# A change to a kernel

A Trainium2 kernel in raw Bass. Each change is traced through the code before it is run; then its result is given, and at the end why.

## The inputs

From the reference program:

~~~python
kernel_name = 'mk_decoder_postln_d1_seqx_r8_44c269'
~~~

The reference program's inputs, by name, type and shape:

~~~text
x: float32 [32, 64, 256]
ctx_512: float32 [32, 64, 64]
L0_attn_Wq: float32 [192, 256]
L0_attn_Wk: float32 [192, 256]
L0_attn_Wv: float32 [384, 256]
L0_attn_Wa: float32 [6, 256]
L0_attn_Wb: float32 [6, 256]
L0_attn_A_log: float32 [6]
L0_attn_dt_bias: float32 [6]
L0_attn_conv_q_w: float32 [192, 1, 4]
L0_attn_conv_k_w: float32 [192, 1, 4]
L0_attn_conv_v_w: float32 [384, 1, 4]
L0_attn_Wg: float32 [384, 256]
L0_attn_norm_w: float32 [64]
L0_attn_Wo: float32 [256, 384]
L0_xattn_q_norm_w: float32 [256]
L0_xattn_k_norm_w: float32 [64]
L0_xattn_w_out: float32 [256, 256]
L0_ffn_wa: float32 [256, 16]
L0_ffn_rg: float32 [16, 256, 128]
L0_ffn_rgb: float32 [16, 128]
L0_ffn_rw1: float32 [16, 256, 128]
L0_ffn_rb1: float32 [16, 128]
L0_ffn_rw2: float32 [16, 128, 256]
L0_ffn_rb2: float32 [16, 256]
L0_ffn_sg: float32 [2, 256, 128]
L0_ffn_sgb: float32 [2, 128]
L0_ffn_sw1: float32 [2, 256, 128]
L0_ffn_sb1: float32 [2, 128]
L0_ffn_sw2: float32 [2, 128, 256]
L0_ffn_sb2: float32 [2, 256]
~~~

## The kernel

This version passes the check below. Parts that the changes do not touch are left out, as marked.

~~~python
from contextlib import ExitStack
import numpy as np
import concourse.bass as bass
from concourse import mybir
F32 = mybir.dt.float32
BF16 = mybir.dt.bfloat16
U32 = mybir.dt.uint32
ALU = mybir.AluOpType
ACT = mybir.ActivationFunctionType
AXX = mybir.AxisListType.X
B, T, D = 32, 64, 256
NTOK = B * T
P = 128
NT = NTOK // P
KD = D // P
H, DK, DV = 6, 32, 64
HH = H // 2
KR = HH * DK
HV = H * DV
KSZ = 4
GT = 512
NG = NTOK // GT
SPG = GT // P
SEQG = GT // T
NCH = 7
ROWS = [KR] * 4 + [P] * 3
CH0 = [0, KR, 2 * KR, 3 * KR, 4 * KR, 4 * KR + P, 4 * KR + 2 * P]
NCHAN = 4 * KR + 3 * P
NGATE = HV + 2 * H
NH, NKV, HD = 16, 4, 16
CKV = NKV * HD
E, SH, F = 16, 2, 128
NE = E + SH
NSLOT = 48
EW = 2 * KD * F + D
BL = 32
HEAD = 16
NEG = -1e30
C_ID = 0
C_LTRI = C_ID + P
C_TM = C_LTRI + P
C_NEG = C_TM + T
C_CAUS = C_NEG + T
C_HSEL = C_CAUS + T
C_HM = C_HSEL + 32
C_KM = C_HM + HH
C_VM = C_KM + 8
C_COS = C_VM + 32
C_SIN = C_COS + HD
C_IOTA = C_SIN + HD
C_K128 = C_IOTA + NE
C_TILE = C_K128 + NT
C_PRE = C_TILE + NSLOT
C_ONE = C_PRE + P
NCONST = C_ONE + P
def constants():
# ... lines 57 to 74 left out
    c[:, C_COS:C_COS + HD] = np.tile(np.cos(emb), (2, 1))
    c[:, C_SIN:C_SIN + HD] = np.tile(np.sin(emb) * sign, (2, 1))
# ... lines 77 to 82 left out
R_ALOG = 0
R_DT = R_ALOG + H
R_QN = R_DT + H
R_KN = R_QN + D
NROW = R_KN + CKV
W_TAP = 0
W_NORM = W_TAP + NCH * KSZ
W_GB = W_NORM + 1
W_B1 = W_GB + NE
NCOL = W_B1 + NE
def at(count):
    return count + HEAD
def alone(eng):
    eng.nop(nofuse=True)
def over(ap, axis, n):
    ap = ap.unsqueeze(axis)
    shape = list(ap.shape)
    shape[axis] = n
    return ap.to_broadcast(shape)
def build(nc, xt_d, x_d, ctx_d, consts_d, row_d, col_d, wc_d, wg_d, wo_d, wout_d, wa_d, wexp_d, bias_d, out_d):
    with ExitStack() as ctx:
        def sb(name, cols, dt=F32):
            return ctx.enter_context(nc.sbuf_tensor(name, [P, cols], dt))
        engine_sems = {"pe": [], "act": [], "dve": [], "pool": []}
        def counted(engine, name):
            s = ctx.enter_context(nc.semaphore(name))
            engine_sems[engine].append(s)
            return s
        def dma_sem(name):
            return ctx.enter_context(nc.semaphore(name))
        def start_counts(eng, name):
            for s in engine_sems[name]:
                eng.sem_inc(s, HEAD)
        scores_dr = nc.dram_tensor("scores_dr", [NT, P, H * T], F32, kind="Internal").ap()
        attend_dr = nc.dram_tensor("attend_dr", [NT, P, H * T], F32, kind="Internal").ap()
        bias_dr = nc.dram_tensor("bias_dr", [3, E * 2 * F + NE * D], BF16, kind="Internal").ap()
        slots_dr = nc.dram_tensor("slots_dr", [(NSLOT + 4) * P, D], F32, kind="Internal").ap()
        expert_dr = nc.dram_tensor("expert_dr", [NSLOT * P, D], F32, kind="Internal").ap()
        inverse_dr = nc.dram_tensor("inverse_dr", [B, 2, BL, 2, HH * BL], F32, kind="Internal").ap()
        BPC = (E * 2 * F + NE * D) // P
# ... lines 123 to 128 left out
        xT = sb("xT", KD * NTOK)
        xn = sb("xn", NT * D)
        arena = sb("arena", 4 * NTOK)
# ... lines 132 to 144 left out
        krope = sb("krope", NT * CKV)
# ... lines 146 to 151 left out
        ps = ctx.enter_context(nc.psum_tensor("ps", [P, 8, 512], F32))
# ... lines 153 to 160 left out
        def tab(k):
            return small[:, k * NT * H:(k + 1) * NT * H]
        T_G, T_C, T_NK, T_RQ, T_A, T_B = range(6)
# ... lines 164 to 171 left out
        s_blk_in = dma_sem("blocks_in")
        s_inv_out = dma_sem("inverse_out")
        s_out = [dma_sem(f"out_done{u}") for u in range(2)]
        s_unit_in = [dma_sem(f"unit_in{u}") for u in range(2)]
        s_idb = counted("dve", "bf16_masks_ready")
        s_xs = counted("pool", "group_staged")
        s_gmm = counted("pe", "gate_projected")
# ... lines 179 to 199 left out
        BANK = [0, 1, 2, 3, 0, 1, 2]
        taps = colp[:, W_TAP:W_TAP + NCH * KSZ].rearrange("p (j k) -> p j k", k=KSZ)
        def bank_free(j, g):
            return NCH * g + (j - 4 if j >= 4 else min(j + 4, 6 if j < 3 else 3) - NCH if j < 3 else 3 - NCH) + 1
# ... lines 204 to 238 left out
                eng.wait_ge(sem, at(3 + 2 * k))
                eng.tensor_tensor(nb[:, h0:h0 + nh, 0:t, t:BL], nb[:, h0:h0 + nh, 0:t, t:BL], prod,
                                  ALU.subtract).then_inc(sem, 1)
        at_s = xT[:, 0:768].rearrange("p (u h t) -> p u h t", u=2, h=H)
        roff = xT[:, 768:1152].rearrange("p (u h t) -> p u h t", u=2, h=H)
        n32 = xT[:, 1152:1536].rearrange("p (u h t) -> p u h t", u=2, h=H)
        vp = xT[:, 1536:2304].rearrange("p (u h t) -> p u h t", u=2, h=H)
        wsol = xT[:, 2304:3072].rearrange("p (u c) -> p u c", u=2)
        ysb = xT[:, 3072:3840].rearrange("p (u c) -> p u c", u=2)
        og = work[:, 7768:8536].rearrange("p (u c) -> p u c", u=2)
        osq = work[:, 8536:9304].rearrange("p (u c) -> p u c", u=2)
        ogT = work[:, 9304:10072].rearrange("p (u k n) -> p u k n", u=2, k=3)
# ... lines 251 to 268 left out
        s_o = counted("pe", "attended_ready")
# ... lines 270 to 287 left out
        kx = work[:, 0:512].rearrange("p (u c) -> p u c", u=2)
# ... lines 289 to 312 left out
        s_kd = counted("dve", "context_dve_step")
        s_ka = counted("act", "context_act_step")
        s_kp = counted("pool", "rotary_pool_step")
        s_kx = counted("pool", "keys_spread")
        s_qr = counted("pool", "queries_rotated_step")
        s_kqt = counted("pe", "keys_queries_turned")
        s_kqe = counted("act", "keys_queries_turned_in_sbuf")
# ... lines 320 to 332 left out
        s_xr2 = counted("dve", "second_residual_added")
# ... lines 334 to 339 left out
        s_rqd = counted("dve", "query_scale_ready")
# ... lines 341 to 351 left out
        def route(k):
            return arena[:, 3072 + k * NT * E:3072 + (k + 1) * NT * E].rearrange("p (n e) -> p n e", e=E)
# ... lines 354 to 413 left out
        s_sd3 = counted("act", "last_layernorm_deviation_ready")
        s_ri3 = counted("dve", "last_layernorm_scale_ready")
        s_ob = counted("dve", "output_rows_ready")
        UIN = 3
        block = ctx.enter_context(nc.Block())
        @block.sync
        def _(sp):
# ... lines 421 to 469 left out
                    sp.dma_start(inverse_dr[:, r, :, f, :], nb_flat[p0:p0 + 32].rearrange("p (i c) -> p i c", i=BL)
                                 ).then_inc(s_inv_out, 16)
            sp.wait_ge(s_inv_out, 16 * 4)
            with sp.Fori(0, NT // 2) as i:
                for u in range(2):
                    n = 2 * i + u
                    sp.wait_ge(s_o, at(n - 1))
                    sp.dma_start(at_s[:, u].rearrange("p h t -> p (h t)"),
                                 attend_dr[bass.ds(n, 1)].rearrange("n p c -> p (n c)")).then_inc(s_unit_in[u], 16)
                    sp.dma_start(roff[:, u], scores_dr[bass.ds(n, 1)].rearrange("n p (h q t) -> (n p) h q t", h=H, q=2)
                                 [:, :, 1]).then_inc(s_unit_in[u], 16)
                    sp.dma_start(n32[:, u].rearrange("p h t -> p (h t)"),
                                 inverse_dr[bass.ds(2 * n, 2)].rearrange("b r i f c -> (b r i) (f c)")
                                 ).then_inc(s_unit_in[u], 16)
            with sp.Fori(0, NT // 2) as i:
                for u in range(2):
                    n = 2 * i + u
# ... lines 487 to 525 left out
        def _(pe):
# ... lines 527 to 541 left out
                def turn_values(j):
                    pe.wait_ge(s_silu, at(NCH * g + 5 + j))
                    alone(pe)
                    if j == 0:
                        pe.wait_ge(s_n2, at(g))
                        alone(pe)
                    else:
                        pe.wait_ge(s_vev, at(3 * g + j))
                        alone(pe)
                    for m in range(SPG):
                        mm = pe.transpose(ps[:, 6, m * P:(m + 1) * P], vs[:, j, m * P:(m + 1) * P], ident)
                    mm.then_inc(s_vtr, 1)
# ... lines 554 to 581 left out
            with pe.Fori(0, NT // 2) as i:
                for u in range(2):
# ... lines 584 to 589 left out
                    pe.matmul(ps[:, u, 0:H * T], idb[:], over(negb[:, 0:T], 1, H),
                              start=False, stop=True).then_inc(s_dmm, 1)
                    pe.wait_ge(s_kst, at(n + 1))
                    pe.wait_ge(s_kblk, at(n + 1))
# ... lines 594 to 604 left out
            pe.wait_ge(s_pw, at(1))
            pe.wait_ge(s_zero, at(3))
            alone(pe)
            def solve_blocks(i):
                for u in range(2):
                    n = 2 * i + u
                    pe.wait_ge(s_vp, at(n + 1))
                    pe.wait_ge(s_unit_in[u], 16 * UIN * (i + 1))
                    pe.wait_ge(s_xr, at(n - 3))
                    alone(pe)
                    for h in range(H):
                        for q in range(4):
                            r = slice(32 * q, 32 * q + 32)
                            mm = pe.matmul(ps[r, u, h * DV:(h + 1) * DV], n32[r, u, h, :], vp[r, u, h, :],
                                           start=True, stop=True)
                    mm.then_inc(s_w0, 1)
            def couple(i):
                for u in range(2):
                    n = 2 * i + u
                    pe.wait_ge(s_w, at(n + 1))
                    pe.wait_ge(s_y, at(n - 1))
                    alone(pe)
                    for h in range(H):
                        for s in range(2):
                            mm = pe.matmul(ps[64 * s + 32:64 * s + 64, 2 + u, h * DV:(h + 1) * DV],
                                           roff[64 * s:64 * s + 32, u, h, :],
                                           wsol[64 * s:64 * s + 32, u, h * DV:(h + 1) * DV], start=True, stop=True)
                    mm.then_inc(s_y0, 1)
            def correct(i):
                for u in range(2):
                    n = 2 * i + u
                    pe.wait_ge(s_y, at(n + 1))
                    pe.wait_ge(s_w2, at(n - 1))
                    alone(pe)
                    for h in range(H):
                        for s in range(2):
                            r = slice(64 * s + 32, 64 * s + 64)
                            mm = pe.matmul(ps[r, 4 + u, h * DV:(h + 1) * DV], n32[r, u, h, :],
                                           ysb[r, u, h * DV:(h + 1) * DV], start=True, stop=True)
                    mm.then_inc(s_z, 1)
            def attend(i):
                for u in range(2):
                    n = 2 * i + u
                    pe.wait_ge(s_w2, at(n + 1))
                    pe.wait_ge(s_ote, at(n - 1))
                    alone(pe)
                    for h in range(H):
                        for s in range(2):
                            r = slice(64 * s, 64 * s + 64)
                            mm = pe.matmul(ps[r, 6 + u, h * DV:(h + 1) * DV], at_s[r, u, h, :],
                                           wsol[r, u, h * DV:(h + 1) * DV], start=True, stop=True)
                    mm.then_inc(s_o, 1)
            def turn_heads(i):
                for u in range(2):
                    n = 2 * i + u
                    pe.wait_ge(s_og2, at(n + 1))
                    alone(pe)
                    for k in range(3):
                        mm = pe.transpose(ps[:, 6 + u, k * P:(k + 1) * P], og[:, u, k * P:(k + 1) * P], ident)
                    mm.then_inc(s_ot, 1)
            def project(i):
                for u in range(2):
                    n = 2 * i + u
                    pe.wait_ge(s_ote, at(n + 1))
                    alone(pe)
                    for k in range(3):
                        mm = pe.matmul(ps[:, u, 0:D], ogT[:, u, k, :], wo3[:, k, :], start=(k == 0), stop=(k == 2))
                    mm.then_inc(s_xo, 1)
            solve_blocks(0)
            couple(0)
            correct(0)
            attend(0)
            with pe.Fori(0, NT // 2 - 1) as i:
                solve_blocks(i + 1)
                couple(i + 1)
                turn_heads(i)
                correct(i + 1)
                project(i)
                attend(i + 1)
            turn_heads(NT // 2 - 1)
            project(NT // 2 - 1)
            pe.wait_ge(s_xr, at(NT))
            pe.wait_ge(s_og, at(NT))
            pe.wait_ge(s_rqd, at(1))
            alone(pe)
            def turn_keys_queries(i):
                for u in range(2):
                    n = 2 * i + u
                    pe.wait_ge(s_kx, at(n + 1))
                    pe.wait_ge(s_qr, at(3 * n + 3))
                    pe.wait_ge(s_xr2, at(n - 3))
                    alone(pe)
                    for w, src in enumerate((kx, qr)):
                        for f in range(2):
                            c = 2 * P * w + P * f
                            mm = pe.transpose(ps[:, u, c:c + P], src[:, u, f * P:(f + 1) * P], ident)
                    mm.then_inc(s_kqt, 1)
            def score(i):
                for u in range(2):
                    n = 2 * i + u
                    pe.wait_ge(s_kqe, at(n + 1))
                    pe.wait_ge(s_kb, at(n + 1))
                    alone(pe)
                    for f in range(2):
                        pe.wait_ge(s_sub, at(2 * (n - 2) + f + 1))
                        alone(pe)
                        bank = 2 + 2 * u + f
                        pe.matmul(ps[:, bank, :], idb[:], over(causb, 1, 8), start=True, stop=False)
                        for s in range(2):
                            q = slice(64 * s, 64 * s + 64)
                            mm = pe.matmul(ps[q, bank, :], kqT[:, u, 1, f, q], kblk[:, u, f, :, q],
                                           start=False, stop=True)
                        mm.then_inc(s_sc, 1)
            def turn_probabilities(i):
                for u in range(2):
                    n = 2 * i + u
                    for f in range(2):
                        pe.wait_ge(s_pr, at(2 * n + f + 1))
                        pe.wait_ge(s_pte, at(2 * n + f - 1))
                        alone(pe)
                        for c in range(4):
                            mm = pe.transpose(ps[:, 6 + f, c * P:(c + 1) * P],
                                              prob[:, u, f, 2 * c:2 * c + 2, :].rearrange("p h k -> p (h k)"), ident)
                        mm.then_inc(s_pt, 1)
            def attend_softmax(i):
                for u in range(2):
                    n = 2 * i + u
                    pe.wait_ge(s_vb, at(n + 1))
                    alone(pe)
                    for f in range(2):
                        pe.wait_ge(s_pte, at(2 * n + f + 1))
                        alone(pe)
                        for s in range(2):
                            for c in range(4):
                                q = slice(c * P + 64 * s, c * P + 64 * s + 64)
                                mm = pe.matmul(ps[32 * c:32 * c + 32, u, f * P + 64 * s:f * P + 64 * s + 64],
                                               vblk[:, u, s, 2 * f + c // 2, :], probT[:, u, f, q], start=True, stop=True)
                    mm.then_inc(s_pv, 1)
            def project_softmax(i):
                for u in range(2):
                    n = 2 * i + u
                    pe.wait_ge(s_ove, at(n + 1))
                    alone(pe)
                    for k in range(KD):
                        mm = pe.matmul(ps[:, u, D:2 * D], oT[:, u, k, :], wout3[:, k, :], start=(k == 0), stop=(k == KD - 1))
                    mm.then_inc(s_xp, 1)
            turn_keys_queries(0)
            score(0)
            turn_keys_queries(1)
            with pe.Fori(0, NT // 2 - 2) as i:
                score(i + 1)
                turn_probabilities(i)
                attend_softmax(i)
                project_softmax(i)
                turn_keys_queries(i + 2)
            score(NT // 2 - 1)
            turn_probabilities(NT // 2 - 2)
            attend_softmax(NT // 2 - 2)
            project_softmax(NT // 2 - 2)
            turn_probabilities(NT // 2 - 1)
            attend_softmax(NT // 2 - 1)
            project_softmax(NT // 2 - 1)
            pe.wait_ge(s_rw, 48)
            with pe.Fori(0, NT // 2) as i:
                for u in range(2):
                    n = 2 * i + u
                    pe.wait_ge(s_x2, at(n + 1))
                    pe.wait_ge(s_xr2, at(NT))
                    pe.wait_ge(s_x2e, at(n - 1))
                    alone(pe)
# ... lines 775 to 786 left out
            def shared_hidden(g):
                for e in range(SH):
                    if g > 0:
                        pe.wait_ge(s_yy, at(SH * (g - 1) + e + 1))
                    for w in range(2):
                        for c in range(KD):
                            o = w * KD * F + c * F
                            mm = pe.matmul(ps[:, 2 * w + e, :], wsh[:, e, o:o + F], x2T3[:, c, g * GT:(g + 1) * GT],
                                           start=(c == 0), stop=(c == KD - 1))
                    mm.then_inc(s_h, 1)
            def shared_outputs(g):
                pe.wait_ge(s_yy, at(SH * (g + 1)))
                for t in range(SPG):
                    if g > 0:
                        pe.wait_ge(s_ac, at(SPG * (g - 1) + t + 1))
                    o = ps[:, 4 + t, 0:D]
                    for e in range(SH):
                        pe.matmul(o, onesb[0:3, :], brow2[0:3, (E + e) * D:(E + e + 1) * D], start=(e == 0), stop=False)
                    for e in range(SH):
                        mm = pe.matmul(o, ybf[:, e, t * P:(t + 1) * P], wsh[:, e, 2 * KD * F:EW],
                                       start=False, stop=(e == SH - 1))
                    mm.then_inc(s_eot, 1)
# ... lines 809 to 814 left out
            pe.matmul(ps[:, 7, 0:NT * E], consts[:, C_ONE:C_ONE + P], chosen.rearrange("p n e -> p (n e)"),
                      start=True, stop=True).then_inc(s_pre, 1)
            shared_hidden(1)
            pe.wait_ge(s_slots, at(1))
# ... lines 819 to 827 left out
            with pe.Fori(0, NSLOT // W4) as i:
# ... lines 829 to 855 left out
                for v in range(W4):
# ... lines 857 to 861 left out
                    pe.matmul(o, yTb[:, v, :], wres[:, bass.ds(which[v] * EW + 2 * KD * F, D)],
                              start=False, stop=True).then_inc(s_yo, 1)
        @block.scalar
        def _(act):
            start_counts(act, "act")
            act.wait_ge(s_cst, 48)
            with act.Fori(0, NG) as g:
                def first_tap(j):
                    act.wait_ge(s_proj, at(NCH * g + j + 1))
                    act.wait_ge(s_silu, at(bank_free(j, g)))
                    act.activation(ybuf[0:ROWS[j], BANK[j], :], ps[0:ROWS[j], BANK[j], :], ACT.Copy,
                                   scale=taps[0:ROWS[j], j, KSZ - 1:KSZ]).then_inc(s_tap0, 1)
                def silu(j):
                    act.wait_ge(s_conv, at(NCH * g + j + 1))
                    if j < 4:
                        dst = arena[0:KR, bass.ds(g * GT + j * NTOK, GT)]
                    else:
                        dst = vs[:, j - 4, :]
                        act.wait_ge(s_vtr, at(3 * (g - 1) + j - 3))
                    act.activation(dst, ybuf[0:ROWS[j], BANK[j], :], ACT.Silu).then_inc(s_silu, 1)
# ... lines 882 to 893 left out
                act.wait_ge(s_sst, at(g))
                act.activation(ssb, ps[:, 7, :], ACT.Copy).then_inc(s_ssev, 1)
                for j in range(3):
                    act.wait_ge(s_vtr, at(3 * g + j + 1))
                    act.activation(
                        vt[:, bass.ds(SPG * HV * g, SPG * HV)].rearrange("p (m c) -> p m c", m=SPG)[:, :, j * P:(j + 1) * P],
                        ps[:, 6, :].rearrange("p (m c) -> p m c", m=SPG), ACT.Copy).then_inc(s_vev, 1)
            a_t, b_t = tab(T_A), tab(T_B)
            act.wait_ge(s_gd, at(2))
# ... lines 903 to 923 left out
            act.wait_ge(s_kd, at(2))
            act.activation(rk, rk, ACT.Sqrt, bias=eps, scale=1.0 / CKV).then_inc(s_ka, 1)
            act.wait_ge(s_zero, at(3))
            def keep_solves(i):
                for u in range(2):
                    n = 2 * i + u
                    act.wait_ge(s_w0, at(n + 1))
                    act.wait_ge(s_o, at(n - 1))
                    act.activation(wsol[:, u, :], ps[:, u, 0:HV], ACT.Copy).then_inc(s_w, 1)
            def keep_coupling(i):
                for u in range(2):
                    n = 2 * i + u
                    act.wait_ge(s_y0, at(n + 1))
                    act.wait_ge(s_z, at(n - 1))
                    act.activation(ysb[:, u, :], ps[:, 2 + u, 0:HV], ACT.Copy).then_inc(s_y, 1)
            def head_roots(i):
                for u in range(2):
                    n = 2 * i + u
                    act.wait_ge(s_ms, at(n + 1))
                    act.activation(ms[:, u, :], ms[:, u, :], ACT.Sqrt, bias=eps, scale=1.0 / DV).then_inc(s_rms, 1)
            def keep_heads(i):
                for u in range(2):
                    n = 2 * i + u
                    act.wait_ge(s_ot, at(n + 1))
                    act.wait_ge(s_xo, at(n - 1))
                    act.activation(ogT[:, u].rearrange("p k n -> p (k n)"), ps[:, 6 + u, 0:3 * P], ACT.Copy).then_inc(s_ote, 1)
            def deviations(i):
                for u in range(2):
                    n = 2 * i + u
                    act.wait_ge(s_bn, at(2 * n + 2))
                    act.activation(sd[:, u, :], mv[:, u, 1:2], ACT.Sqrt, bias=eps).then_inc(s_sd, 1)
# ... lines 955 to 967 left out
            act.activation(rq_tab, rq_tab, ACT.Sqrt, bias=eps16, scale=float(HD)).then_inc(s_rqa, 1)
            def keep_keys_queries(i):
                for u in range(2):
                    n = 2 * i + u
                    act.wait_ge(s_kqt, at(n + 1))
                    act.wait_ge(s_kb, at(n - 1))
                    act.wait_ge(s_sc, at(2 * (n - 1)))
                    act.activation(kqT[:, u].rearrange("p w f n -> p (w f n)"), ps[:, u, :], ACT.Copy).then_inc(s_kqe, 1)
            def exponentials(i):
                for u in range(2):
                    n = 2 * i + u
                    for f in range(2):
                        act.wait_ge(s_sub, at(2 * n + f + 1))
                        alone(act)
                        act.activation(prob[:, u, f], prob[:, u, f], ACT.Exp,
                                       scale=rq_tab[:, bass.ds(n, 1)]).then_inc(s_exp, 1)
            def keep_probabilities(i):
                for u in range(2):
                    n = 2 * i + u
                    for f in range(2):
                        act.wait_ge(s_pt, at(2 * n + f + 1))
                        act.wait_ge(s_pv, at(n - 1))
                        act.activation(probT[:, u, f, :], ps[:, 6 + f, :], ACT.Copy).then_inc(s_pte, 1)
            def keep_attended(i):
                for u in range(2):
                    n = 2 * i + u
                    act.wait_ge(s_pv, at(n + 1))
                    act.wait_ge(s_xp, at(n - 1))
                    act.activation(oT[:, u].rearrange("p f n -> p (f n)"), ps[:, u, 0:D], ACT.Copy).then_inc(s_ove, 1)
            keep_keys_queries(0)
            exponentials(0)
            keep_keys_queries(1)
            with act.Fori(0, NT // 2 - 2) as i:
                keep_probabilities(i)
                exponentials(i + 1)
                keep_attended(i)
                keep_keys_queries(i + 2)
            keep_probabilities(NT // 2 - 2)
            exponentials(NT // 2 - 1)
            keep_attended(NT // 2 - 2)
# ... lines 1008 to 1011 left out
            with act.Fori(0, NT // 2) as i:
                for u in range(2):
# ... lines 1014 to 1017 left out
                    act.activation(x2Ts[:, u], src, ACT.Copy)
                    act.activation(x2T3[:, :, bass.ds(n * P, P)], src, ACT.Copy).then_inc(s_x2e, 1)
                for u in range(2):
                    n = 2 * i + u
# ... lines 1022 to 1024 left out
            def stage_rows(m):
                if m >= 2:
                    act.wait_ge(s_scat[m % 2], 128 * (m // 2) + 16)
                act.activation(xst[:, m % 2, :], xn[:, m * 4 * D:(m + 1) * 4 * D], ACT.Copy).then_inc(s_xst, 1)
            act.wait_ge(s_x2c, at(NT))
            stage_rows(0)
# ... lines 1031 to 1041 left out
            with act.Fori(0, NSLOT // W4) as i:
                for v in range(W4):
                    j = W4 * i + v
                    act.wait_ge(s_xgt, at(j + 1))
                    act.wait_ge(s_hh, at(j - W4 + 1))
                    act.activation(xgT[:, v].rearrange("p k n -> p (k n)"), ps[:, 2 * v, 0:D], ACT.Copy).then_inc(s_xge, 1)
                for v in range(W4):
                    j = W4 * i + v
# ... lines 1050 to 1052 left out
                for v in range(W4):
                    j = W4 * i + v
                    act.wait_ge(s_yo, at(j + 1))
                    act.wait_ge(s_yout[v], 16 * i + 16)
                    act.activation(yob[:, v, :], ps[:, 2 * v + 1, D:2 * D], ACT.Copy).then_inc(s_yoe, 1)
            with act.Fori(0, NT // 8) as i:
                for b in range(2):
# ... lines 1060 to 1158 left out
            def finish_solution(i):
                for u in range(2):
                    n = 2 * i + u
                    dve.wait_ge(s_z, at(n + 1))
                    dve.tensor_tensor(wsol[:, u, :], wsol[:, u, :], ps[:, 4 + u, 0:HV], ALU.subtract).then_inc(s_w2, 1)
            def gate_values(i):
                for u in range(2):
                    n = 2 * i + u
                    dve.wait_ge(s_o, at(n + 1))
                    dve.wait_ge(s_sgr, at(n + 1))
                    dve.wait_ge(s_ot, at(n - 1))
                    dve.tensor_tensor(og[:, u, :], ps[:, 6 + u, 0:HV], sgr[:, u, :], ALU.mult).then_inc(s_og, 1)
            def head_squares(i):
                for u in range(2):
                    n = 2 * i + u
                    dve.wait_ge(s_osq, at(n + 1))
                    dve.wait_ge(s_rr, at(n - 1))
                    dve.tensor_reduce(ms[:, u, :], osq[:, u, :].rearrange("p (h t) -> p h t", h=H), AXX,
                                      ALU.add).then_inc(s_ms, 1)
            def head_scales(i):
                for u in range(2):
                    n = 2 * i + u
                    dve.wait_ge(s_rms, at(n + 1))
                    dve.wait_ge(s_og2, at(n - 1))
                    dve.reciprocal(rs[:, u, :], ms[:, u, :]).then_inc(s_rr, 1)
            def add_residual(i):
                for u in range(2):
                    n = 2 * i + u
                    dve.wait_ge(s_xo, at(n + 1))
                    dve.wait_ge(s_x1, at(n - 1))
                    dve.tensor_tensor(xr[:, u, :], ps[:, u, 0:D], xn[:, bass.ds(n * D, D)], ALU.add).then_inc(s_xr, 1)
            def row_moments(i):
                for u in range(2):
                    n = 2 * i + u
                    dve.wait_ge(s_xr, at(n + 1))
                    dve.wait_ge(s_sd, at(n - 1))
                    dve.bn_stats(bn[:, u, :], xr[:, u, :]).then_inc(s_bn, 1)
                    dve.wait_ge(s_bn, at(2 * n + 1))
                    alone(dve)
                    dve.bn_aggr(mv[:, u, :], bn[:, u, :]).then_inc(s_bn, 1)
            def norm_rows(i):
                for u in range(2):
                    n = 2 * i + u
                    dve.wait_ge(s_sd, at(n + 1))
                    dve.reciprocal(rsd[:, u, :], sd[:, u, :]).then_inc(s_rsd, 1)
                    dve.wait_ge(s_rsd, at(n + 1))
                    dve.tensor_scalar(xn[:, bass.ds(n * D, D)], xr[:, u, :], mv[:, u, 0:1], rsd[:, u, :],
                                      ALU.subtract, ALU.mult).then_inc(s_x1, 1)
                    dve.scalar_tensor_tensor(rq_tab[:, bass.ds(n, 1)], mv[:, u, 1:2], rsd[:, u, :], rsd[:, u, :],
                                             ALU.mult, ALU.mult).then_inc(s_rq, 1)
# ... lines 1209 to 1225 left out
            def shift_scores(i):
                for u in range(2):
                    n = 2 * i + u
                    for f in range(2):
                        sc = ps[:, 2 + 2 * u + f, :].rearrange("p (h k) -> p h k", h=8)
                        dve.wait_ge(s_sc, at(2 * n + f + 1))
                        dve.tensor_reduce(mxs[:, u, f], sc, AXX, ALU.max).then_inc(s_mx, 1)
                        dve.wait_ge(s_mx, at(2 * n + f + 1))
                        dve.wait_ge(s_pt, at(2 * (n - 2) + f + 1))
                        dve.tensor_tensor(prob[:, u, f], sc, over(mxs[:, u, f], 2, T), ALU.subtract).then_inc(s_sub, 1)
            def normalise(i):
                for u in range(2):
                    n = 2 * i + u
                    for f in range(2):
                        m = 2 * n + f
                        dve.wait_ge(s_exp, at(m + 1))
                        dve.tensor_reduce(sms[:, u, f], prob[:, u, f], AXX, ALU.add).then_inc(s_sum, 1)
                        dve.wait_ge(s_sum, at(2 * m + 1))
                        dve.reciprocal(sri[:, u, f], sms[:, u, f]).then_inc(s_sum, 1)
                        dve.wait_ge(s_sum, at(2 * m + 2))
                        dve.tensor_tensor(prob[:, u, f], prob[:, u, f], over(sri[:, u, f], 2, T),
                                          ALU.mult).then_inc(s_pr, 1)
# ... lines 1248 to 1285 left out
            def routed(ins):
                ins.then_inc(s_rt, 1)
                steps[0] += 1
                dve.wait_ge(s_rt, at(steps[0]))
# ... lines 1290 to 1304 left out
            def shared_products(g):
                for e in range(SH):
                    m = SH * g + e
                    dve.wait_ge(s_ge, at(m + 1))
                    if g > 0:
                        dve.wait_ge(s_eot, at(SPG * g))
                    dve.scalar_tensor_tensor(ybf[:, e, :], ps[:, 2 + e, :], colp[:, E + e + W_B1:E + e + W_B1 + 1],
                                             hbuf[:, e, :], ALU.add, ALU.mult).then_inc(s_yy, 1)
            def shared_sums(g):
                dve.wait_ge(s_xst, at(g + 1))
                for t in range(SPG):
                    n = SPG * g + t
                    dve.wait_ge(s_eot, at(n + 1))
                    row = xn[:, n * D:(n + 1) * D]
                    dve.scalar_tensor_tensor(row, row, 2.0, ps[:, 4 + t, 0:D], ALU.mult, ALU.add).then_inc(s_ac, 1)
# ... lines 1320 to 1324 left out
            def running_sum(a, b, n):
                d = 1
                while d < n:
                    dve.tensor_copy(b[:, 0:d], a[:, 0:d])
                    routed(dve.tensor_tensor(b[:, d:n], a[:, d:n], a[:, 0:n - d], ALU.add))
                    a, b, d = b, a, 2 * d
                return a
# ... lines 1332 to 1389 left out
            def norm_last(i, b):
                m = 2 * i + b
                dve.wait_ge(s_sd3, at(m + 1))
                dve.reciprocal(ri3[:, b, :], sd3[:, b, :]).then_inc(s_ri3, 1)
                dve.wait_ge(s_ri3, at(m + 1))
                dve.wait_ge(s_out[b], 16 * i + 16)
                for t in range(4):
                    n = 4 * m + t
                    ins = dve.tensor_scalar(ob[:, b, t * D:(t + 1) * D], xn[:, bass.ds(n * D, D)], mv3[:, b, t, 0:1],
                                            ri3[:, b, t:t + 1], ALU.subtract, ALU.mult)
                ins.then_inc(s_ob, 1)
# ... lines 1401 to 1406 left out
        def _(pool):
# ... lines 1408 to 1438 left out
            def turned(ins):
                ins.then_inc(s_kp, 1)
            for w0, nh, (cosw, sinw) in ((R_QN, NH, rope_q), (R_KN, NKV, rope_k)):
                w = rowp[:, w0:w0 + nh * HD]
                turned(pool.tensor_tensor(cosw.rearrange("p (h c) -> p h c", h=nh), w.rearrange("p (h c) -> p h c", h=nh),
                                          over(consts[:, C_COS:C_COS + HD], 1, nh), ALU.mult))
                for z in range(2):
                    turned(pool.tensor_tensor(sinw.rearrange(halves, h=nh, z=2)[:, :, z],
                                              w.rearrange(halves, h=nh, z=2)[:, :, 1 - z],
                                              over(consts[:, C_SIN + 8 * z:C_SIN + 8 * z + 8], 1, nh), ALU.mult))
            pool.wait_ge(s_kp, at(6))
            pool.wait_ge(s_kd, at(4))
            turned(pool.tensor_tensor(kt1.rearrange("p (n c) -> p n c", c=CKV), ctx3, over(rope_k[0], 1, NT), ALU.mult))
            for h in range(NKV):
                for z in range(2):
                    a, b = HD * h + 8 * z, HD * h + 8 * (1 - z)
                    turned(pool.tensor_tensor(kt2.rearrange("p (n c) -> p n c", c=CKV)[:, :, a:a + 8], ctx3[:, :, b:b + 8],
                                              over(rope_k[1][:, a:a + 8], 1, NT), ALU.mult))
            pool.wait_ge(s_kp, at(15))
            turned(pool.tensor_tensor(krope[:], kt1, kt2, ALU.add))
            pool.wait_ge(s_blk_in, 16 * 12)
            invert(pool, s_invp, 2, 1, tmp_p)
            def scale_values(i):
                for u in range(2):
                    n = 2 * i + u
                    pool.wait_ge(s_w0, at(n - 1))
                    pool.tensor_tensor(vp[:, u], vt[:, bass.ds(n * HV, HV)].rearrange("p (h t) -> p h t", h=H),
                                       over(small[:, bass.ds(n * H + T_NK * NT * H, H)], 2, DV), ALU.mult).then_inc(s_vp, 1)
            def scale_gate(i):
                for u in range(2):
                    n = 2 * i + u
                    pool.wait_ge(s_og, at(n - 1))
                    pool.tensor_tensor(sgr[:, u, :].rearrange("p (h t) -> p h t", h=H),
                                       sg[:, bass.ds(n * HV, HV)].rearrange("p (h t) -> p h t", h=H),
                                       over(small[:, bass.ds(n * H + T_RQ * NT * H, H)], 2, DV), ALU.mult).then_inc(s_sgr, 1)
            def square_heads(i):
                for u in range(2):
                    n = 2 * i + u
                    pool.wait_ge(s_og, at(n + 1))
                    pool.wait_ge(s_ms, at(n - 1))
                    pool.tensor_tensor(osq[:, u, :], og[:, u, :], og[:, u, :], ALU.mult).then_inc(s_osq, 1)
            def norm_heads(i):
                for u in range(2):
                    n = 2 * i + u
                    pool.wait_ge(s_rr, at(n + 1))
                    o3 = og[:, u, :].rearrange("p (h t) -> p h t", h=H)
                    pool.wait_ge(s_osq, at(n + 1))
                    pool.tensor_tensor(o3, o3, over(rs[:, u, :], 2, DV), ALU.mult).then_inc(s_og2, 1)
            scale_values(0)
            scale_gate(0)
# ... lines 1489 to 1493 left out
            square_heads(NT // 2 - 1)
            norm_heads(NT // 2 - 1)
            pool.wait_ge(s_kp, at(16))
            with pool.Fori(0, NT // 2) as i:
                for u in range(2):
                    n = 2 * i + u
                    pool.wait_ge(s_kqt, at(n - 1))
                    pool.tensor_copy(kx[:, u, :].rearrange("p (g r c) -> p g r c", g=NKV, r=4),
                                     over(krope[:, bass.ds(n * CKV, CKV)].rearrange("p (g c) -> p g c", g=NKV), 2, 4)
                                     ).then_inc(s_kx, 1)
                    pool.wait_ge(s_x1, at(n + 1))
                    row = xn[:, bass.ds(n * D, D)]
                    pool.tensor_tensor(qt1[:, u, :], row, rope_q[0], ALU.mult)
# ... lines 1507 to 1510 left out
                        ins.then_inc(s_qr, 1)
                    pool.wait_ge(s_qr, at(3 * n + 2))
                    pool.tensor_tensor(qr[:, u, :], qt1[:, u, :], qt2[:, u, :], ALU.add).then_inc(s_qr, 1)
                for u in range(2):
                    n = 2 * i + u
                    pool.wait_ge(s_kqe, at(n + 1))
                    pool.wait_ge(s_sc, at(2 * (n - 1)))
                    for f in range(2):
                        ins = pool.tensor_tensor(kblk[:, u, f], over(kqT[:, u, 0, f, :], 1, 8),
                                                 over(consts[:, C_KM:C_KM + 8], 2, P), ALU.mult)
                    ins.then_inc(s_kb, 1)
                for u in range(2):
                    n = 2 * i + u
                    pool.wait_ge(s_vin[u], 32 * (i + 1))
                    pool.wait_ge(s_pv, at(n - 1))
# ... lines 1526 to 1528 left out
                                                 over(consts[:, C_VM:C_VM + 32].rearrange("p (z c) -> p z c", z=2), 1, NKV),
                                                 ALU.mult)
                    ins.then_inc(s_vb, 1)
            pool.wait_ge(s_slots, at(1))
            pool.wait_ge(s_zero_in, 16 * (NSLOT + 2))
            with pool.Fori(0, NT // 8) as i:
                for b in range(2):
# ... lines 1536 to 1559 left out
def kernel(**inputs):
# ... lines 1561 to 1571 left out
    col[:, W_NORM] = _np.tile(a["L0_attn_norm_w"], 2)
# ... lines 1573 to 1591 left out
    for name in arrays:
        arrays[name] = _np.ascontiguousarray(arrays[name], dtype=_np.float32)
        args.append(nc.dram_tensor(name + "_dram", arrays[name].shape, F32, kind="ExternalInput").ap())
    out = nc.dram_tensor("out_dram", (NTOK, D), F32, kind="ExternalOutput").ap()
# ... lines 1596 to 1599 left out
~~~

## The check

Each version is built for the chip and then run in the instruction-level simulator with its race detector on. The run must end, and the outputs must be finite and agree with the reference within bounds. A version can fail by a data race, a semaphore race, a deadlock, NaN or inf, wrong values, a read of memory that it has not written, or a refusal by the build. The simulator fills memory that was never written with NaN and refuses most reads of bytes that still belong to an earlier tile.

## Change 1, to the kernel above

~~~diff
--- before.py
+++ after.py
@@ -172,7 +172,7 @@
         s_blk_in = dma_sem("blocks_in")
         s_inv_out = dma_sem("inverse_out")
         s_out = [dma_sem(f"out_done{u}") for u in range(2)]
-        s_unit_in = [dma_sem(f"unit_in{u}") for u in range(2)]
+        s_pair_in = [dma_sem(f"pair_in{b}") for b in range(2)]
         s_idb = counted("dve", "bf16_masks_ready")
         s_xs = counted("pool", "group_staged")
         s_gmm = counted("pe", "gate_projected")
@@ -239,12 +239,12 @@
                 eng.wait_ge(sem, at(3 + 2 * k))
                 eng.tensor_tensor(nb[:, h0:h0 + nh, 0:t, t:BL], nb[:, h0:h0 + nh, 0:t, t:BL], prod,
                                   ALU.subtract).then_inc(sem, 1)
-        at_s = xT[:, 0:768].rearrange("p (u h t) -> p u h t", u=2, h=H)
-        roff = xT[:, 768:1152].rearrange("p (u h t) -> p u h t", u=2, h=H)
-        n32 = xT[:, 1152:1536].rearrange("p (u h t) -> p u h t", u=2, h=H)
-        vp = xT[:, 1536:2304].rearrange("p (u h t) -> p u h t", u=2, h=H)
-        wsol = xT[:, 2304:3072].rearrange("p (u c) -> p u c", u=2)
-        ysb = xT[:, 3072:3840].rearrange("p (u c) -> p u c", u=2)
+        at_s = xT[:, 0:1536].rearrange("p (b u h t) -> p b u h t", b=2, u=2, h=H)
+        roff = xT[:, 1536:2304].rearrange("p (b u h t) -> p b u h t", b=2, u=2, h=H)
+        n32 = xT[:, 2304:3072].rearrange("p (b u h t) -> p b u h t", b=2, u=2, h=H)
+        vp = xT[:, 3072:3840].rearrange("p (u h t) -> p u h t", u=2, h=H)
+        wsol = arena[:, 6144:6912].rearrange("p (u c) -> p u c", u=2)
+        ysb = arena[:, 6912:7680].rearrange("p (u c) -> p u c", u=2)
         og = work[:, 7768:8536].rearrange("p (u c) -> p u c", u=2)
         osq = work[:, 8536:9304].rearrange("p (u c) -> p u c", u=2)
         ogT = work[:, 9304:10072].rearrange("p (u k n) -> p u k n", u=2, k=3)
@@ -313,7 +313,7 @@
         s_kd = counted("dve", "context_dve_step")
         s_ka = counted("act", "context_act_step")
         s_kp = counted("pool", "rotary_pool_step")
-        s_kx = counted("pool", "keys_spread")
+        s_kx = counted("act", "keys_spread")
         s_qr = counted("pool", "queries_rotated_step")
         s_kqt = counted("pe", "keys_queries_turned")
         s_kqe = counted("act", "keys_queries_turned_in_sbuf")
@@ -414,7 +414,7 @@
         s_sd3 = counted("act", "last_layernorm_deviation_ready")
         s_ri3 = counted("dve", "last_layernorm_scale_ready")
         s_ob = counted("dve", "output_rows_ready")
-        UIN = 3
+        PIN = 4
         block = ctx.enter_context(nc.Block())
         @block.sync
         def _(sp):
@@ -470,17 +470,18 @@
                     sp.dma_start(inverse_dr[:, r, :, f, :], nb_flat[p0:p0 + 32].rearrange("p (i c) -> p i c", i=BL)
                                  ).then_inc(s_inv_out, 16)
             sp.wait_ge(s_inv_out, 16 * 4)
-            with sp.Fori(0, NT // 2) as i:
-                for u in range(2):
-                    n = 2 * i + u
-                    sp.wait_ge(s_o, at(n - 1))
-                    sp.dma_start(at_s[:, u].rearrange("p h t -> p (h t)"),
-                                 attend_dr[bass.ds(n, 1)].rearrange("n p c -> p (n c)")).then_inc(s_unit_in[u], 16)
-                    sp.dma_start(roff[:, u], scores_dr[bass.ds(n, 1)].rearrange("n p (h q t) -> (n p) h q t", h=H, q=2)
-                                 [:, :, 1]).then_inc(s_unit_in[u], 16)
-                    sp.dma_start(n32[:, u].rearrange("p h t -> p (h t)"),
-                                 inverse_dr[bass.ds(2 * n, 2)].rearrange("b r i f c -> (b r i) (f c)")
-                                 ).then_inc(s_unit_in[u], 16)
+            with sp.Fori(0, NT // 4) as k:
+                for b in range(2):
+                    i = 2 * k + b
+                    sp.wait_ge(s_o, at(2 * (i - 1)))
+                    sp.dma_start(at_s[:, b].rearrange("p u h t -> p u (h t)"),
+                                 attend_dr[bass.ds(2 * i, 2)].rearrange("n p c -> p n c")).then_inc(s_pair_in[b], 16)
+                    for u in range(2):
+                        sp.dma_start(roff[:, b, u], scores_dr[bass.ds(2 * i + u, 1)].rearrange(
+                            "n p (h q t) -> (n p) h q t", h=H, q=2)[:, :, 1]).then_inc(s_pair_in[b], 16)
+                    sp.dma_start(n32[:, b].rearrange("p u h t -> p u (h t)"),
+                                 inverse_dr[bass.ds(4 * i, 4)].rearrange("(n s) r i f c -> (s r i) n (f c)", s=2)
+                                 ).then_inc(s_pair_in[b], 16)
             with sp.Fori(0, NT // 2) as i:
                 for u in range(2):
                     n = 2 * i + u
@@ -605,20 +606,22 @@
             pe.wait_ge(s_pw, at(1))
             pe.wait_ge(s_zero, at(3))
             alone(pe)
-            def solve_blocks(i):
+            def solve_blocks(k, b):
+                i = 2 * k + b
                 for u in range(2):
                     n = 2 * i + u
                     pe.wait_ge(s_vp, at(n + 1))
-                    pe.wait_ge(s_unit_in[u], 16 * UIN * (i + 1))
+                    pe.wait_ge(s_pair_in[b], 16 * PIN * (k + 1))
                     pe.wait_ge(s_xr, at(n - 3))
                     alone(pe)
                     for h in range(H):
                         for q in range(4):
                             r = slice(32 * q, 32 * q + 32)
-                            mm = pe.matmul(ps[r, u, h * DV:(h + 1) * DV], n32[r, u, h, :], vp[r, u, h, :],
+                            mm = pe.matmul(ps[r, u, h * DV:(h + 1) * DV], n32[r, b, u, h, :], vp[r, u, h, :],
                                            start=True, stop=True)
                     mm.then_inc(s_w0, 1)
-            def couple(i):
+            def couple(k, b):
+                i = 2 * k + b
                 for u in range(2):
                     n = 2 * i + u
                     pe.wait_ge(s_w, at(n + 1))
@@ -627,10 +630,11 @@
                     for h in range(H):
                         for s in range(2):
                             mm = pe.matmul(ps[64 * s + 32:64 * s + 64, 2 + u, h * DV:(h + 1) * DV],
-                                           roff[64 * s:64 * s + 32, u, h, :],
+                                           roff[64 * s:64 * s + 32, b, u, h, :],
                                            wsol[64 * s:64 * s + 32, u, h * DV:(h + 1) * DV], start=True, stop=True)
                     mm.then_inc(s_y0, 1)
-            def correct(i):
+            def correct(k, b):
+                i = 2 * k + b
                 for u in range(2):
                     n = 2 * i + u
                     pe.wait_ge(s_y, at(n + 1))
@@ -639,10 +643,11 @@
                     for h in range(H):
                         for s in range(2):
                             r = slice(64 * s + 32, 64 * s + 64)
-                            mm = pe.matmul(ps[r, 4 + u, h * DV:(h + 1) * DV], n32[r, u, h, :],
+                            mm = pe.matmul(ps[r, 4 + u, h * DV:(h + 1) * DV], n32[r, b, u, h, :],
                                            ysb[r, u, h * DV:(h + 1) * DV], start=True, stop=True)
                     mm.then_inc(s_z, 1)
-            def attend(i):
+            def attend(k, b):
+                i = 2 * k + b
                 for u in range(2):
                     n = 2 * i + u
                     pe.wait_ge(s_w2, at(n + 1))
@@ -651,7 +656,7 @@
                     for h in range(H):
                         for s in range(2):
                             r = slice(64 * s, 64 * s + 64)
-                            mm = pe.matmul(ps[r, 6 + u, h * DV:(h + 1) * DV], at_s[r, u, h, :],
+                            mm = pe.matmul(ps[r, 6 + u, h * DV:(h + 1) * DV], at_s[r, b, u, h, :],
                                            wsol[r, u, h * DV:(h + 1) * DV], start=True, stop=True)
                     mm.then_inc(s_o, 1)
             def turn_heads(i):
@@ -670,29 +675,32 @@
                     for k in range(3):
                         mm = pe.matmul(ps[:, u, 0:D], ogT[:, u, k, :], wo3[:, k, :], start=(k == 0), stop=(k == 2))
                     mm.then_inc(s_xo, 1)
-            solve_blocks(0)
-            couple(0)
-            correct(0)
-            attend(0)
-            with pe.Fori(0, NT // 2 - 1) as i:
-                solve_blocks(i + 1)
-                couple(i + 1)
+            def solve_and_project(i, k, b):
+                solve_blocks(k, b)
+                couple(k, b)
                 turn_heads(i)
-                correct(i + 1)
+                correct(k, b)
                 project(i)
-                attend(i + 1)
+                attend(k, b)
+            solve_blocks(0, 0)
+            couple(0, 0)
+            correct(0, 0)
+            attend(0, 0)
+            with pe.Fori(0, NT // 4 - 1) as k:
+                solve_and_project(2 * k, k, 1)
+                solve_and_project(2 * k + 1, k + 1, 0)
+            solve_and_project(NT // 2 - 2, NT // 4 - 1, 1)
             turn_heads(NT // 2 - 1)
             project(NT // 2 - 1)
             pe.wait_ge(s_xr, at(NT))
             pe.wait_ge(s_og, at(NT))
-            pe.wait_ge(s_rqd, at(1))
             alone(pe)
             def turn_keys_queries(i):
                 for u in range(2):
                     n = 2 * i + u
                     pe.wait_ge(s_kx, at(n + 1))
                     pe.wait_ge(s_qr, at(3 * n + 3))
-                    pe.wait_ge(s_xr2, at(n - 3))
+                    pe.wait_ge(s_xr2, at(n - 5))
                     alone(pe)
                     for w, src in enumerate((kx, qr)):
                         for f in range(2):
@@ -726,10 +734,12 @@
                             mm = pe.transpose(ps[:, 6 + f, c * P:(c + 1) * P],
                                               prob[:, u, f, 2 * c:2 * c + 2, :].rearrange("p h k -> p (h k)"), ident)
                         mm.then_inc(s_pt, 1)
-            def attend_softmax(i):
+            def attend_softmax(i, last=False):
                 for u in range(2):
                     n = 2 * i + u
                     pe.wait_ge(s_vb, at(n + 1))
+                    if not last:
+                        pe.wait_ge(s_kqe, at(n + 5))
                     alone(pe)
                     for f in range(2):
                         pe.wait_ge(s_pte, at(2 * n + f + 1))
@@ -753,16 +763,16 @@
             turn_keys_queries(1)
             with pe.Fori(0, NT // 2 - 2) as i:
                 score(i + 1)
+                turn_keys_queries(i + 2)
                 turn_probabilities(i)
                 attend_softmax(i)
                 project_softmax(i)
-                turn_keys_queries(i + 2)
             score(NT // 2 - 1)
             turn_probabilities(NT // 2 - 2)
-            attend_softmax(NT // 2 - 2)
+            attend_softmax(NT // 2 - 2, last=True)
             project_softmax(NT // 2 - 2)
             turn_probabilities(NT // 2 - 1)
-            attend_softmax(NT // 2 - 1)
+            attend_softmax(NT // 2 - 1, last=True)
             project_softmax(NT // 2 - 1)
             pe.wait_ge(s_rw, 48)
             with pe.Fori(0, NT // 2) as i:
@@ -994,14 +1004,26 @@
                     act.wait_ge(s_pv, at(n + 1))
                     act.wait_ge(s_xp, at(n - 1))
                     act.activation(oT[:, u].rearrange("p f n -> p (f n)"), ps[:, u, 0:D], ACT.Copy).then_inc(s_ove, 1)
+            def spread_keys(i):
+                for u in range(2):
+                    n = 2 * i + u
+                    act.wait_ge(s_kqt, at(n - 1))
+                    alone(act)
+                    act.activation(kx[:, u, :].rearrange("p (g r c) -> p g r c", g=NKV, r=4),
+                                   over(krope[:, bass.ds(n * CKV, CKV)].rearrange("p (g c) -> p g c", g=NKV), 2, 4),
+                                   ACT.Copy).then_inc(s_kx, 1)
+            act.wait_ge(s_kp, at(16))
+            spread_keys(0)
             keep_keys_queries(0)
+            spread_keys(1)
             exponentials(0)
             keep_keys_queries(1)
             with act.Fori(0, NT // 2 - 2) as i:
+                spread_keys(i + 2)
+                keep_keys_queries(i + 2)
                 keep_probabilities(i)
                 exponentials(i + 1)
                 keep_attended(i)
-                keep_keys_queries(i + 2)
             keep_probabilities(NT // 2 - 2)
             exponentials(NT // 2 - 1)
             keep_attended(NT // 2 - 2)
@@ -1498,9 +1520,6 @@
                 for u in range(2):
                     n = 2 * i + u
                     pool.wait_ge(s_kqt, at(n - 1))
-                    pool.tensor_copy(kx[:, u, :].rearrange("p (g r c) -> p g r c", g=NKV, r=4),
-                                     over(krope[:, bass.ds(n * CKV, CKV)].rearrange("p (g c) -> p g c", g=NKV), 2, 4)
-                                     ).then_inc(s_kx, 1)
                     pool.wait_ge(s_x1, at(n + 1))
                     row = xn[:, bass.ds(n * D, D)]
                     pool.tensor_tensor(qt1[:, u, :], row, rope_q[0], ALU.mult)
~~~

### Trace

1. Hunks in order.
 - Semaphores: `s_unit_in[u]` becomes `s_pair_in[b]`, and `UIN = 3` becomes `PIN = 4`.
 - Views: `at_s`, `roff`, `n32` gain a `b` dimension in xT 0:3072. `vp` moves to xT 3072:3840, `wsol` and `ysb` to arena 6144:7680.
 - `s_kx` moves from the pool list to the act list.
 - SP: the first load loop goes by pairs, two buffers.
 - PE, delta phase: `solve_blocks`, `couple`, `correct`, `attend` take `(k, b)`; a new `solve_and_project` drives them. `pe.wait_ge(s_rqd, at(1))` goes.
 - PE, softmax phase: the `s_xr2` wait goes from `n - 3` to `n - 5`, `attend_softmax` gains `s_kqe at(n + 5)`, and `turn_keys_queries(i + 2)` moves from the end of the loop body to just after `score(i + 1)`.
 - ACT: `spread_keys` is new, and `keep_keys_queries(i + 2)` moves to the front of the loop body.
 - Pool: the copy into `kx` goes.

2. Views. `at_s` is 2·2·6·64 = 1536 columns, `roff` and `n32` are 2·2·6·32 = 768 each, and `vp` is 2·6·64 = 768. They end at 3840 of xT's KD·NTOK = 4096. `wsol` and `ysb` end at 7680 of arena's 8192. All are F32 and stay inside their tensors.

3. Load counts. Each pair posts one `at_s`, two `roff` and one `n32` DMA, so 4·16 = 64 on `s_pair_in[b]`. PE waits `16 * PIN * (k + 1)`: 64 at k = 0, 256 at k = 3. Could a later fill of the same buffer meet an earlier wait? SP waits `s_o, at(2 * (i - 1))`; for i = 2 that is two finished units, 0 and 1, which were the readers of buffer 0. PE had then passed its wait on that fill. For i = 7 the count is 12, covering pair 5. The DMA skill page's warning about DMAs in flight sharing one semaphore is met by waiting for the full total.

4. DMA shapes. `inverse_dr[bass.ds(4 * i, 4)]` read as `(s r i) n (f c)` has strides s 12288, r 6144, i 192, which fold to 128 rows of step 192; n steps 24576, and f c is 192 contiguous. The target `n32[:, b]` as `p u (h t)` is 128×2×192. Sequence 4i + 2u + s is what the old slice `2 * n` gave. `at_s` gets 128×2×384. Dim 0 alone walks partitions on the SBUF side.

5. Pair schedule on PE. The prologue is pair 0. The loop, k = 0..2, gives `(2k, k, 1)`, solving pair 2k+1, and `(2k+1, k+1, 0)`, solving pair 2k+2. The last call `(6, 3, 1)` solves pair 7, then heads and project for 7. Every pair occurs once, in the old order.

6. Arena overlap. `silu` put chunk j = 3 in arena from column 6144. ACT writes `wsol` only after `s_w0`, and PE's solve stands after the score phase in its stream. Inversion reads are behind `s_inv_out`, and so behind `s_pair_in`. Other tenants of arena and of xT 3072:3840 stand in lines left out; nothing printed shows a clash.

7. Removed `s_rqd` wait. Who else protects `rq_tab` for `exponentials`? ACT waits `s_sub`, which DVE increments in `shift_scores`. ScalarE, VectorE and GpSimdE queues are strict FIFO by the PSUM skill page. The DVE position of the `s_rqd` increment is left out, so this stays without a finding.

8. Bank u in the softmax phase. `turn_keys_queries` for unit n overwrites all 512 columns. With the move, the last attend and project there was unit n − 6, so `s_xr2 at(n - 5)` is the right count. `attend_softmax` of unit n now follows the transposes of unit n + 4, whose reader is `keep_keys_queries`; `s_kqe at(n + 5)` counts that unit. At i = 5, n = 10 and 11 wait for 15 and 16 units, which exist. The `last=True` calls follow `score(7)`, which waited for all of `s_kqe`. The bank order is sound.

9. Do the new ACT positions stall? `spread_keys(i + 2)` waits `s_kqt at(n - 1)`, the transposes of pair i + 1, issued earlier by PE. `keep_keys_queries(i + 2)` waits for `turn_keys_queries(i + 2)`. ACT's remaining work of trip i, such as `keep_probabilities(i)`, now sits behind that wait. So everything hangs on whether PE can finish `turn_keys_queries(i + 2)` before `turn_probabilities(i)`.

10. What does `turn_keys_queries(2)` need, at loop trip i = 0? For u = 0, n = 4:
 - `s_kx at(5)`: ACT gives units 0 to 3 before its loop and 4 in `spread_keys(2)`. Available.
 - `s_xr2 at(-1)`: 15, covered by HEAD.
 - `s_qr at(3 * n + 3)` = at(15): Pool must have finished unit 4's `qr`, which belongs to Pool trip i = 2.

11. Can Pool reach trip 2? A Pool trip has three blocks in order: queries for both units, `kblk` for both, `vblk` for both, all in one `pool.Fori(0, NT // 2)`. In trip 0 the `vblk` block waits `s_pv at(-1)` and `at(0)`, both met by HEAD. In trip 1 the queries of units 2 and 3 wait `s_kqt at(1)`, `at(2)`, met by `turn_keys_queries(0)`. The `kblk` block waits `s_kqe` up to at(4), from `keep_keys_queries(1)`, and `s_sc at(2)`, `at(4)`, from `score(0)`. All of these come. Then the `vblk` block, u = 0, n = 2, meets `pool.wait_ge(s_pv, at(n - 1))` = at(1).

12. Who gives `s_pv` its first real increment? Only `mm.then_inc(s_pv, 1)` in `attend_softmax`; `start_counts` brings the count to 16, and 17 is wanted. The first call is `attend_softmax(0)` in the PE loop at i = 0, and the changed order is `score(i + 1)`, `turn_keys_queries(i + 2)`, `turn_probabilities(i)`, `attend_softmax(i)`. So PE stands at `s_qr at(15)` before it can issue the attend that Pool wants.

13. Does anything break the ring? `s_qr` is `counted("pool")`; its unit-4 increments come in trip 2, behind trip 1's `vb` wait. After trip 1's queries units 0 to 3 have given 12, so the value stays 28 while PE wants 31. The part left out between the `qr` lines cannot bring a later trip forward, and the part inside the `vblk` block lies after the printed wait. In the old order `attend_softmax(0)` stood before `turn_keys_queries(2)`, so units 0 and 1 released Pool. `score(1)` before it needs only `kblk` of units 2 and 3, so PE surely arrives at the stuck wait.

14. Weighing. The loads, the buffers by pair, and the bank counts for the moved transposes hold on the printed lines. The moved `turn_keys_queries(i + 2)` closes a cycle: PE waits for Pool's unit 4 queries, Pool waits on `s_pv` for unit 0's attention, and that stands later in PE's own stream. ACT is held too, at `s_kqt` in `keep_keys_queries(2)`. The cycle does not depend on timing. Unseen memory overlaps remain only possible. The forecast is a deadlock in the first trip of the softmax loop.

Verdict before the run: it deadlocks (chance of passing: 3 in 100).

### Result

The version deadlocked.

~~~text
DeadlockException: Deadlock detected!
simulate(): machine quiescent with 8 timeline(s) still parked — deadlock:
  Core 0: PE waits for PL, PL waits for PE.
  The program has branches, so an instruction said to be still to come may never run.
  Core 0: PE is stuck at I-1535 (RegisterAlu, just before kernel.py:708): queries_rotated_step (Sem178) is 28 and must be >= 31. PL I-5107 (TensorTensor, kernel.py:1527) adds 1 on each pass of its loop, and PL is stuck in that loop at I-5174; 5 more instructions would add to it.
  Core 0: PL is stuck at I-5174 (TensorTensor, kernel.py:1546): softmax_outputs_ready (Sem191) is 16 and must be >= 17. PE I-1638 (Matmult, kernel.py:750) would add 1, but comes 62 instructions after I-1535, where PE is stuck; 5 more instructions would add to it.
  Core 0: ACT is stuck at I-2819 (EventSemaphore, just before kernel.py:985): keys_queries_turned (Sem179) is 20 and must be >= 21. PE I-1541 (Matmult, kernel.py:708) would add 1, but comes 5 instructions after I-1535, where PE is stuck; 1 more instruction would add to it.
  Core 0: DVE is stuck at I-3882 (TensorTensor, kernel.py:1257): probabilities_turned (Sem189) is 16 and must be >= 17. PE I-1574 (Matmult, kernel.py:734) would add 1, but comes 20 instructions after I-1535, where PE is stuck; 11 more instructions would add to it.
  Core 0: SP is stuck at I-268 (EventSemaphore, just before kernel.py:491
~~~

## Trying a fix

Steps 10 to 13 found it: PE wants `queries_rotated_step` 31 against 28, Pool wants `softmax_outputs_ready` 17 against 16. ACT and DVE wait behind PE. The Pool loop must rotate pair i + 2 ahead of `vblk` for pair i + 1; this keeps PE's new order.

~~~diff
--- before.py
+++ after.py
@@ -1517,5 +1517,5 @@
             norm_heads(NT // 2 - 1)
             pool.wait_ge(s_kp, at(16))
-            with pool.Fori(0, NT // 2) as i:
+            def rotate_queries(i):
                 for u in range(2):
                     n = 2 * i + u
@@ -1531,4 +1531,5 @@
                     pool.wait_ge(s_qr, at(3 * n + 2))
                     pool.tensor_tensor(qr[:, u, :], qt1[:, u, :], qt2[:, u, :], ALU.add).then_inc(s_qr, 1)
+            def mask_keys(i):
                 for u in range(2):
                     n = 2 * i + u
@@ -1539,4 +1540,5 @@
                                                  over(consts[:, C_KM:C_KM + 8], 2, P), ALU.mult)
                     ins.then_inc(s_kb, 1)
+            def mask_values(i):
                 for u in range(2):
                     n = 2 * i + u
@@ -1549,4 +1551,11 @@
                                                  ALU.mult)
                     ins.then_inc(s_vb, 1)
+            rotate_queries(0)
+            with pool.Fori(0, NT // 2 - 1) as i:
+                rotate_queries(i + 1)
+                mask_keys(i)
+                mask_values(i)
+            mask_keys(NT // 2 - 1)
+            mask_values(NT // 2 - 1)
             pool.wait_ge(s_slots, at(1))
             pool.wait_ge(s_zero_in, 16 * (NSLOT + 2))
~~~

Rotating pair i + 2 now follows only `vblk` of pair i, which needs attention of pair i - 1, already issued by PE. Its `s_kqt` wait needs pair i + 1, also issued. All eight pairs keep their counts, and `qr` stays guarded by `s_kqt`. The remaining risks are the left-out lines inside the new functions, and tenants of arena and xT that the deadlock could have hidden. Neither looks likely to fail. Chance of passing: 82 in 100.

The patched version passed the check.

The run confirms that the Pool split ends the deadlock; nothing ran on a chip. It cures the fault and keeps change 1 whole. Two words go too far: "follows only `vblk` of pair i" omits `kblk` of pair i, and "must rotate" omits moving `turn_keys_queries(i + 2)` back together with the `s_kqe` and `s_xr2` waits and the order of ACT's `keep_keys_queries(i + 2)`, which undoes that part of change 1. Given up: `mask_keys(i)` now waits behind `rotate_queries(i + 1)`. The arena and xT tenants remain unread.

## Why change 1 failed

The messages show the deciding rule: each engine's stream stops at an unmet wait, so nothing behind it can signal. The Pool loop's block order, left as it was, had been safe because `turn_keys_queries(i + 2)` stood last in the PE body, after `attend_softmax(i)`. The skill's debugging page lists unsatisfiable semaphore waits as a cause of hangs, so a chip would hang likewise (not run).

The trace in hindsight. Steps 10 to 13 decided it, and the failing run bore them out. Step 9's ACT stall is confirmed too: `keep_keys_queries(2)` wants at(5) = 21 and sees 20.

Step 13 is false in "`score(1)` before it needs only `kblk` of units 2 and 3": `score` also waits `s_kqe` at(3) and at(4), and `s_sub` at(1) to at(4). DVE's `shift_scores(0)` gives the latter, its `s_pt` waits being at(-3) to at(0), so PE still arrives.

Steps 6 and 7 rested on left-out lines (arena tenants, the `s_rqd` position), which the failing run did not settle. The patched version passed with those edits unchanged, and no second fault showed.

To carry over. When a call is moved earlier in one engine's loop, list the counts it waits for and check that the engine giving them does not first wait, directly or through other engines, on something the moved call now precedes, counting trips with the semaphore's head start.
